# A change to a kernel

A Trainium2 kernel in raw Bass. Each change is traced through the code before it is run; then its result is given, and at the end why.

## The inputs

From the reference program:

~~~python
kernel_name = 'mk_sandwich_d1_jaxref_r2_2f6a4d'
~~~

The reference program's inputs, by name, type and shape:

~~~text
L0_attn_x: float32 [8, 1024, 512]
L0_attn_A: float32 [128, 128]
L0_attn_B_w: float32 [128, 512]
L0_attn_B_b: float32 [128]
L0_attn_C_w: float32 [512, 128]
L0_attn_C_b: float32 [512]
L0_attn_D_w: float32 [512, 512]
L0_attn_D_b: float32 [512]
L0_attn_s_w1: float32 [256, 512]
L0_attn_s_b1: float32 [256]
L0_attn_s_w2: float32 [128, 256]
L0_attn_s_b2: float32 [128]
L0_attn_g_w: float32 [512, 512]
L0_attn_g_b: float32 [512]
L0_ffn_Ws1: float32 [512, 256]
L0_ffn_Ws2: float32 [256, 512]
L0_ffn_W1: float32 [8, 512, 256]
L0_ffn_W2: float32 [8, 256, 512]
L0_ffn_Wr: float32 [512, 8]
~~~

## The kernel

This version passes the check below. Parts that the changes do not touch are left out, as marked.

~~~python
from contextlib import ExitStack
import concourse.bass as bass
from concourse import mybir
ALU = mybir.AluOpType
ACT = mybir.ActivationFunctionType
AX = mybir.AxisListType
F32 = mybir.dt.float32
F32R = mybir.dt.float32r
I32 = mybir.dt.int32
P = 128
EPS = 1e-5
def build(nc, x, A, AT, BwT, Bb, CwT, Cb, DwT, Db, s1T, s1b, s2T, s2b, gwT, gb, Ws1, Ws2, W1, W2, Wr, eye, out):
    NB, T, D = x.shape
    NS = A.shape[0]
    NE, _, FH = W1.shape
    KD = D // P
    KF = FH // P
    L = T // P
    MS = 4
    NM = L // MS
# ... lines 21 to 25 left out
    with ExitStack() as ctx:
        def sb(name, shape, dt=F32):
            return ctx.enter_context(nc.sbuf_tensor(name, shape, dt))
        def sem(name):
            return ctx.enter_context(nc.semaphore(name))
# ... lines 31 to 33 left out
        s2_w = pair("s2w", KF * NS)
# ... lines 35 to 38 left out
        f1_w = pair("f1w", KD * FH)
        RC = 2 * NE
        f2_hi = sb("f2w_hi", [P, KD * RC + KF * D], F32R)
        f2_lo = sb("f2w_lo", [P, KF * D], F32R)
        ones2 = sb("ones2", [P, P], F32R)
        bias_y = sb("bias_y", [P, D], F32R)
        bias_g = sb("bias_g", [P, D], F32R)
        xin = sb("xin", [P, L, D])
        xres = sb("xres", [P, L, D])
        work = sb("work", [P, L, D])
        xT_hi = sb("xT_hi", [P, L, KD, P], F32R)
        xT_lo = sb("xT_lo", [P, L, KD, P], F32R)
        x2T_hi = sb("x2T_hi", [P, MS, KD, P], F32R)
        x2T_lo = sb("x2T_lo", [P, MS, KD, P], F32R)
        h1_hi = sb("h1_hi", [P, KF, MS * P], F32R)
        h1_lo = sb("h1_lo", [P, KF, MS * P], F32R)
        h2_hi = sb("h2_hi", [P, KF, MS * P], F32R)
        h2_lo = sb("h2_lo", [P, KF, MS * P], F32R)
        hf = sb("hf", [P, 2, MS * P])
        sg = sb("sg", [P, MS * P])
        u = sb("u", [P, L, P])
        carry = sb("carry", [P, P + 1])
        hs_hi = sb("hs_hi", [P, 2, P], F32R)
        hs_lo = sb("hs_lo", [P, 2, P], F32R)
        POW = [1, 2, 3, 4, 5, 6, 7, 8, 16, 24, 32, 64, 96, 128, 256, 384, 512]
        apt = sb("apt", [P, len(POW), P])
        ident = sb("ident", [P, P])
        comb = sb("comb", [RC, NE])
        b_col = sb("b_col", [P, 4])
        negh = sb("negh", [P, MS])
        first_sigmoid = sb("first_sigmoid", [P, 1])
        st6 = sb("st6", [P, 4, 6])
        mv1 = sb("mv1", [P, L, 2])
        ve1 = sb("ve1", [P, L])
        rs1 = sb("rs1", [P, L])
        mvv = sb("mvv", [P, L, 2])
# ... lines 75 to 80 stand in the diff
        lgt = sb("lgt", [P, MS * NE])
        mx8 = sb("mx8", [P, MS, 8])
        dif = sb("dif", [P, NB * L])
        flag = sb("flag", [P, 4])
        flag_i = sb("flag_i", [P, 1], I32)
        TR = [ctx.enter_context(nc.psum_tensor(f"TR{i}", [P, 512], F32)) for i in range(2)]
        TM = [ctx.enter_context(nc.psum_tensor(f"TM{i}", [P, 512], F32)) for i in range(3)]
        FM = [ctx.enter_context(nc.psum_tensor(f"FM{i}", [P, 512], F32)) for i in range(2)]
        SC = ctx.enter_context(nc.psum_tensor("SC", [P, 512], F32))
        BODY = dict(g_done=L, scan_done=12, y_done=L, t_done=L, w1_done=NM * KF, r_done=NM, rt_done=NM, w2_done=L,
# ... lines 91 to 97 stand in the diff
                    l1_var=NM, xn_ok=L, ft_lo=L, h1_ok=NM * KF, h1hi_ok=NM * KF, u_ok=NM,
                    l1_rs=NM, h1lo_ok=NM * KF, xin_ld0=16, xin_ld1=16)
        S = {n: sem(n) for n in (*BODY, *PREP)}
        w_ld = {n: sem("ld_" + n) for n in ("a", "comb", "small", "s1", "b", "s2", "bias", "g", "d", "c", "f1", "f2", "r")}
        chain = sem("dve_chain")
        hi_ok = sem("weights_hi")
        lo_dve = sem("weights_lo_dve")
        lo_pool = sem("weights_lo_pool")
        pw_mm = sem("pw_mm")
        pw_cp = sem("pw_cp")
        last_out = sem("last_outs")
        last_st = sem("last_stores")
        exp_ok = sem("exp_ok")
        chain_end = sem("chain_end")
        flag_dve = sem("flag_dve")
        flag_pool = sem("flag_pool")
        flag_ok = sem("flag_ok")
        EDGE = {n: sem("routed_" + n) for n in (
            "x_in", "o_ok", "o_st", "w_in0", "w_in1", "w_free", "ws_in", "var", "rs", "xn", "tr", "xt", "lg", "d", "e",
            "pr", "h", "hr", "hr1", "y", "acc")}
        def body_at(name, b, i=0):
            k = BODY[name]
            return b * k + (k if k == 16 else i + 1)
        def prep_at(name, n, i=0):
            k = PREP[name]
            return n * k + (k if k == 16 else i + 1)
        xres_f = xres[:, :, :].rearrange("p a b -> p (a b)")
        work_f = work[:, :, :].rearrange("p a b -> p (a b)")
        brow, grow = u[:, 0:MS, :].rearrange("p a b -> p (a b)"), sg[:, :]
        PA = u[:, L - 2, :]
        PP = [u[:, L - 1, :], carry[:, 1:P + 1]]
        raw = {"s1": work_f[:, 0:KD * FH], "b": work_f[:, KD * FH:KD * (FH + NS)],
               "s2": u[:, MS:MS + KF, :].rearrange("p a b -> p (a b)"),
               "by": brow, "bg": grow,
               "g": xres_f[:, KD * D:2 * KD * D], "d": xres_f[:, 0:KD * D], "c": work_f[:, 3 * D:4 * D],
               "f1": work_f[:, 4 * D:4 * D + KD * FH], "f2": work_f[:, 6 * D:6 * D + KF * D],
               "r": lgt[:, :]}
        BIAS_ROWS = [(0, Cb, brow), (32, Cb, brow), (64, Db, brow), (96, Db, brow), (0, gb, grow), (32, gb, grow)]
        def kt(ap, n):
            return ap.rearrange("p (k n) -> p k n", n=n)
        R_hi = f2_hi[:, 0:KD * RC].rearrange("p (k c) -> p k c", c=RC)
        F2H = f2_hi[:, KD * RC:]
        PARTS = {"s1": s1_w, "b": b_w, "s2": s2_w, "by": (bias_y, bias_y), "bg": (bias_g, bias_g), "g": g_w, "d": d_w,
                 "c": c_w, "f1": f1_w}
# ... lines 142 to 148 left out
        def low_part(eng, name):
            eng.wait_ge(hi_ok, HI[name])
            return eng.tensor_tensor(PARTS[name][1], raw[name], PARTS[name][0].bitcast(F32), ALU.subtract)
# ... lines 152 to 179 left out
        def shift(name):
            return -1 if name in TAIL else 1 if name[0] in PREPS else 0
# ... lines 182 to 184 left out
        def before(ring, name, rep):
            size, order = ring
            i, back = order.index(name), 0
            while True:
# ... lines 189 to 193 left out
                if 0 <= rep + back + shift(order[i]) < NB:
# ... lines 195 to 203 left out
        def wait_free(eng, ring, name, b, rep, freed):
# ... lines 205 to 207 left out
            batch_of = b + (back + shift(prev))
            item = int(prev[1]) if len(prev) == 2 else KF * int(prev[1]) + int(prev[2])
# ... lines 210 to 215 left out
        HF_FREED = {"w": "h2lo_ok", "r": "rt_done", "h": "h1lo_ok"}
        NT = NB * L
        q_x1, q_xn, q_acc, q_o = (work[:, i, :] for i in range(4))
        q_xT = work[:, 4, :].rearrange("p (k n) -> p k n", n=P)
        q_h = [work[:, 5, i * FH:(i + 1) * FH].rearrange("p (f n) -> p f n", n=P) for i in range(2)]
        q_small = work[:, 6, :]
        q_mv, q_rs, q_d = q_small[:, 0:2], q_small[:, 2:3], q_small[:, 3:4]
        q_lg, q_mx, q_pr = q_small[:, 8:16], q_small[:, 16:24], q_small[:, 24:24 + NE]
        q_wr = xres[:, 0, 0:KD * NE].rearrange("p (k n) -> p k n", n=NE)
# ... lines 225 to 228 left out
        q_s1 = rows(xres, 2).rearrange("p (k n) -> p k n", n=FH)
        q_s2 = rows(xres, 4).rearrange("p (k n) -> p k n", n=D)
        x1_t = x1_dram.rearrange("b t d -> (b t) d")
        out_t = out.rearrange("b t d -> (b t) d")
        def take(eng, name, n=1):
            eng.wait_ge(EDGE[name], n)
            eng.sem_inc(EDGE[name], -n)
# ... lines 236 to 240 left out
        def _(eng):
# ... lines 242 to 254 left out
            for row, src, dst in BIAS_ROWS:
                eng.dma_start(dst[row:row + 1, :], src[None, :]).then_inc(w_ld["bias"], 16)
# ... lines 257 to 259 left out
            with nc.allow_non_contiguous_dma(reason="bias columns"):
# ... lines 261 to 271 left out
            def one_pass(b, rep):
                if rep + 1 < NB:
                    eng.wait_ge(S["ft_done"], prep_at("ft_done", b, L - 1))
                    for m in range(NM):
# ... lines 276 to 278 left out
                for m in range(NM):
                    js = slice(m * MS, (m + 1) * MS)
                    if rep > 0:
                        if m == NM - 1:
                            eng.wait_ge(S["out_ok"], body_at("out_ok", b - 1, L - 1))
                            eng.dma_start(out_v[b - 1][:, js, :], work[:, js, :]).then_inc(S[f"out_st{m}"], 16)
                        eng.wait_ge(S["x1_st" + str(m)], body_at("x1_st" + str(m), b - 1))
                        if m < NM - 1:
                            eng.wait_ge(S["out_ok"], body_at("out_ok", b - 1, m * MS + MS - 1))
                    eng.dma_start(xres[:, js, :], x_v[b][:, js, :]).then_inc(S[f"xres_ld{m}"], 16)
                for m in range(NM):
                    js = slice(m * MS, (m + 1) * MS)
                    eng.wait_ge(S["x1_ok"], body_at("x1_ok", b, m * MS + MS - 1))
                    eng.dma_start(x1_v[b][:, js, :], xres[:, js, :]).then_inc(S[f"x1_st{m}"], 16)
                for m in range(NM - 1):
                    js = slice(m * MS, (m + 1) * MS)
                    eng.wait_ge(S["out_ok"], body_at("out_ok", b, m * MS + MS - 1))
                    eng.dma_start(out_v[b][:, js, :], work[:, js, :]).then_inc(S[f"out_st{m}"], 16)
# ... lines 297 to 300 left out
            for j in range(MS, L):
                if j < L - 2:
                    eng.wait_ge(S["out_ok"], body_at("out_ok", NB - 1, j))
                else:
                    eng.wait_ge(last_out, j - (L - 2) + 1)
                eng.dma_start(out_v[NB - 1][:, j, :], work[:, j, :]).then_inc(last_st, 16)
# ... lines 307 to 309 left out
            for m in range(NM):
                eng.wait_ge(S[f"x1_st{m}"], body_at(f"x1_st{m}", NB - 1))
            with if_routed(eng):
# ... lines 313 to 315 left out
                eng.sem_inc(EDGE["w_free"], 2)
# ... lines 317 to 329 left out
        def _(eng):
# ... lines 331 to 334 left out
            def power(i):
                if i == 0:
                    eng.wait_ge(w_ld["a"], 3 * 16)
                else:
                    eng.wait_ge(pw_cp, i)
                _, lhsT, rhs = POWERS[i]
                eng.matmul(SC[:, 0:P], lhsT, rhs, start=True, stop=True).then_inc(pw_mm, 1)
            def scan_step(b, rep, i):
                if i == 0:
                    eng.wait_ge(S["u_ok"], prep_at("u_ok", b, NM - 1))
# ... lines 345 to 387 left out
            def T(b, rep, j):
                wait_free(eng, TR_RING, f"t{j}", b, rep, TR_FREED)
                eng.wait_ge(S["xn2_ok"], body_at("xn2_ok", b, j))
                transposes(tr_bank(f"t{j}"), work[:, j, :]).then_inc(S["t_done"], 1)
# ... lines 392 to 398 left out
            def W1f(b, rep, m, f):
                name = f"w{m}{f}"
                i = b + shift(name)
# ... lines 402 to 417 left out
            def RT(b, rep, m):
                i = b + shift(f"r{m}")
# ... lines 420 to 425 left out
            def W2(b, rep, j):
                m, s = divmod(j, MS)
                i = b + shift(f"z{j}")
                if s == 0:
                    eng.wait_ge(S["h2hi_ok"], body_at("h2hi_ok", i, KF * m + KF - 1))
                    eng.wait_ge(S["h2lo_ok"], body_at("h2lo_ok", i, KF * m + KF - 1))
# ... lines 432 to 435 left out
                for f in range(KF):
                    c = slice(s * P, (s + 1) * P)
                    r = mm3(z_bank(rep, j)[:, :], (h2_hi[:, f, c], h2_lo[:, f, c]),
                            (F2H[:, f * D:(f + 1) * D], f2_lo[:, f * D:(f + 1) * D]), f == 0, f == KF - 1)
# ... lines 440 to 459 left out
            def SG(b, rep, m):
                wait_free(eng, FM_RING, f"s{m}", b, rep, FM_FREED)
                ps = fm_bank(f"s{m}")[:, :]
                for f in range(KF):
                    hi, lo = [w[:, f * NS:(f + 1) * NS] for w in s2_w]
                    eng.wait_ge(S["h1hi_ok"], prep_at("h1hi_ok", b + 1, KF * m + f))
                    eng.matmul(ps, hi, h1_hi[:, f, :], start=(f == 0), stop=False)
                    eng.matmul(ps, lo, h1_hi[:, f, :], start=False, stop=False)
                    eng.wait_ge(S["h1lo_ok"], prep_at("h1lo_ok", b + 1, KF * m + f))
                    r = eng.matmul(ps, hi, h1_lo[:, f, :], start=False, stop=(f == KF - 1))
# ... lines 470 to 568 left out
            for i in range(6):
                power(i)
            FT(*a, 0)
            power(6)
            FT(*a, 1)
            power(7)
            FT(*a, 2)
            power(8)
            FT(*a, 3)
            power(9)
            power(10)
            parts_of("s1", lo_pool, LO_POOL)
            H(*a, 0, 0)
            power(11)
            H(*a, 0, 1)
            power(12)
            FT(*a, 4)
            power(13)
            parts_of("b", lo_dve, LO_DVE)
            B(*a, 0)
            power(14)
            FT(*a, 5)
            power(15)
            parts_of("s2", lo_dve, LO_DVE)
            SG(*a, 0)
            power(16)
            FT(*a, 6)
            power(17)
            FT(*a, 7)
            power(18)
            power(19)
            H(*a, 1, 0)
            power(20)
            H(*a, 1, 1)
            power(21)
            B(*a, 1)
            power(22)
            SG(*a, 1)
            power(23)
# ... lines 608 to 622 left out
            for f in range(KF):
# ... lines 624 to 628 left out
            def routed_ffn(w1, w2):
                for f in range(KF):
# ... lines 631 to 635 left out
                for f in range(KF):
                    r = eng.matmul(TM[1][:, :], q_h[1][:, f, :], w2[:, f, :], start=(f == 0), stop=(f == KF - 1))
                r.then_inc(EDGE["y"], 1)
                take(eng, "acc")
            with if_routed(eng):
                take(eng, "ws_in", 48)
                with eng.Fori(0, NT) as t:
# ... lines 643 to 649 left out
                    routed_ffn(q_s1, q_s2)
                    with eng.Fori(0, NE // 2) as e:
                        for s in range(2):
                            take(eng, f"w_in{s}", 32)
                            routed_ffn(q_w1[s], q_w2[s])
                            eng.sem_inc(EDGE["w_free"], 1)
        @block.scalar
        def _(eng):
            def high_part(name):
                load = "bias" if name in ("by", "bg") else name
                eng.wait_ge(w_ld[load], 16 * (len(BIAS_ROWS) if load == "bias" else 1))
                eng.activation(PARTS[name][0], raw[name], ACT.Copy).then_inc(hi_ok, 1)
            def copy_power(i):
                eng.wait_ge(pw_mm, i + 1)
                eng.activation(POWERS[i][0], SC[:, 0:P], ACT.Copy).then_inc(pw_cp, 1)
            def gate(b, rep, j):
                eng.wait_ge(S["g_done"], body_at("g_done", b, j))
                if j % MS == 0 and rep > 0:
                    m = j // MS
                    eng.wait_ge(S[f"out_st{m}"], body_at(f"out_st{m}", b - 1))
                elif rep == 0 and j in (0, 2, 3, 4):
                    eng.wait_ge(*{0: (lo_pool, LO_POOL["s1"]), 2: (lo_dve, LO_DVE["b"]), 3: (lo_pool, LO_POOL["c"]),
                                  4: (lo_pool, LO_POOL["f2"])}[j])
                eng.activation(work[:, j, :], tm_bank(f"g{j}")[:, :], ACT.Sigmoid).then_inc(S["gate_ok"], 1)
            def hs(b, rep, j):
                if j < L - 1:
                    eng.wait_ge(S["scan_ok"], body_at("scan_ok", b, 5 + j))
                if j >= 2:
                    eng.wait_ge(S["y_done"], body_at("y_done", b, j - 2))
                src = u[:, j, :] if j < L - 1 else carry[:, 1:P + 1]
                eng.activation(hs_hi[:, j % 2, :], src, ACT.Copy).then_inc(S["hs_hi_ok"], 1)
            def t_hi(b, rep, j):
                eng.wait_ge(S["t_done"], body_at("t_done", b, j))
                if j == 0 and rep > 0:
                    eng.wait_ge(S["r_done"], body_at("r_done", b - 1, NM - 1))
                elif j % MS == 0 and j:
# ... lines 686 to 691 stand in the diff
                    eng.wait_ge(S["y_done"], body_at("y_done", b, j))
                eng.activation(xT_hi[:, j, :, :], ft_bank(rep, j)[:, :].rearrange("p (k n) -> p k n", n=P), ACT.Copy)\
                   .then_inc(S["ft_hi"], 1)
            def hidden(b, rep, m, f):
                name = f"w{m}{f}"
                i = b + shift(name)
                eng.wait_ge(S["w1_done"], body_at("w1_done", i, KF * m + f))
                wait_free(eng, HF_RING, name, b, rep, HF_FREED)
                eng.activation(hf_row(name), fm_bank(name)[:, :], ACT.Relu).then_inc(S["relu_ok"], 1)
                eng.wait_ge(S["relu_ok"], body_at("relu_ok", i, KF * m + f))
                eng.activation(hf_row(name), hf_row(name), ACT.Square).then_inc(S["sq_ok"], 1)
            def lg(b, rep, m):
                name = f"r{m}"
                eng.wait_ge(S["r_done"], body_at("r_done", b + shift(name), m))
                wait_free(eng, HF_RING, name, b, rep, HF_FREED)
                eng.activation(hf_row(name)[0:RC, :], fm_bank(name)[0:RC, :], ACT.Copy).then_inc(S["lg_ok"], 1)
            def sig(b, rep, m, f):
                name = f"h{m}{f}"
                eng.wait_ge(S["h_done"], prep_at("h_done", b + 1, KF * m + f))
                wait_free(eng, HF_RING, name, b, rep, HF_FREED)
                eng.activation(hf_row(name), fm_bank(name)[:, :], ACT.Sigmoid, bias=b_col[:, f:f + 1])\
                   .then_inc(S["sig_ok"], 1)
            def s_gate(b, rep, m):
                eng.wait_ge(S["s_done"], prep_at("s_done", b + 1, m))
                if m or rep >= 0:
                    eng.wait_ge(S["u_ok"], prep_at("u_ok", b + 1 if m else b, (m - 1) % NM))
                eng.activation(sg[:, :], fm_bank(f"s{m}")[:, :], ACT.Sigmoid, bias=b_col[:, 2:3])\
                   .then_inc(S["s_ok"], 1)
            def zn(b, rep, j):
                eng.wait_ge(S["z_nm"], body_at("z_nm", b + shift(f"z{j}"), j))
                eng.activation(work[:, j, :], z_bank(rep, j)[:, :], ACT.Identity, bias=nmz[:, j:j + 1],
                               scale=rsz[:, j:j + 1]).then_inc(S["zn_ok"], 1)
            def tail_and_scan(b, rep):
                a = (b, rep)
                tail = rep > 0
                gate(*a, 0)
                if tail:
                    hidden(*a, 1, 0)
                    hidden(*a, 1, 1)
                gate(*a, 1)
                if tail:
                    lg(*a, 1)
                    zn(*a, 4)
                gate(*a, 2)
                if tail:
                    zn(*a, 5)
                hs(*a, 0)
                hs(*a, 1)
                if tail:
                    zn(*a, 6)
                gate(*a, 3)
                if tail:
                    zn(*a, 7)
            def body(b, rep):
                a = (b, rep)
                prep = rep + 1 < NB
                hs(*a, 2)
                gate(*a, 4)
                hs(*a, 3)
# ... lines 751 to 771 stand in the diff
                t_hi(*a, 3)
# ... lines 773 to 789 stand in the diff
                    zn(*a, 2)
                    sig(*a, 1, 1)
                    zn(*a, 3)
                    t_hi(*a, 7)
# ... lines 794 to 801 stand in the diff
                    t_hi(*a, 7)
                    zn(*a, 1)
                    zn(*a, 2)
            eng.wait_ge(lo_pool, LO_POOL["constants"])
            eng.activation(first_sigmoid[:, :], negh[:, 0:1], ACT.Sigmoid)
            a = (-1, -1)
            for i in range(5):
                copy_power(i)
            high_part("s1")
            copy_power(5)
            for j in range(MS):
                ft_hi(*a, j)
                copy_power(6 + j)
            copy_power(10)
            high_part("b")
            high_part("s2")
            high_part("by")
            high_part("bg")
            high_part("g")
            eng.wait_ge(w_ld["small"], 3 * 16)
            sig(*a, 0, 0)
            copy_power(11)
            sig(*a, 0, 1)
            copy_power(12)
            ft_hi(*a, 4)
            copy_power(13)
            high_part("d")
            copy_power(14)
            ft_hi(*a, 5)
            copy_power(15)
            eng.wait_ge(lo_dve, LO_DVE["biases"])
            s_gate(*a, 0)
            copy_power(16)
            ft_hi(*a, 6)
            copy_power(17)
            ft_hi(*a, 7)
# ... lines 838 to 861 left out
            eng.wait_ge(S["top_ok"], body_at("top_ok", NB - 1, NM - 1))
# ... lines 863 to 882 left out
        def _(eng):
            def link(ins):
                ins.then_inc(chain, 1)
                eng.wait_ge(chain, 1)
                eng.sem_inc(chain, -1)
            def stats(src, i, mv):
                link(eng.bn_stats(st6[:, i, :], src))
                link(eng.bn_aggr(mv, st6[:, i, :]))
# ... lines 891 to 897 left out
                    eng.tensor_scalar(ve1[:, js], mv1[:, js, 1], EPS, None, ALU.add).then_inc(S["l1_var"], 1)
            def ln1_norm(n, j):
                eng.wait_ge(S["l1_rs"], prep_at("l1_rs", n, j // MS))
                eng.tensor_scalar(xin[:, j, :], xin[:, j, :], mv1[:, j, 0:1], rs1[:, j:j + 1],
                                  ALU.subtract, ALU.mult).then_inc(S["xn_ok"], 1)
            def scan_add(b, rep, i):
                eng.wait_ge(S["scan_done"], body_at("scan_done", b, i))
                if i == 0:
                    if rep > 0:
                        eng.wait_ge(S["hs_hi_ok"], body_at("hs_hi_ok", b - 1, L - 1))
                    r = eng.tensor_tensor(carry[:, 1:P + 1], SC[:, 0:P], u[:, L - 1, :], ALU.add)
                elif i <= 4:
                    s = 4 ** (i - 1)
                    r = eng.tensor_tensor(carry[:, 1 + s:P + 1], SC[:, s:P], carry[:, 1 + s:P + 1], ALU.add)
                else:
                    j = i - 5
                    r = eng.tensor_tensor(u[:, j, :], SC[:, 0:P], u[:, j, :], ALU.add)
                r.then_inc(S["scan_ok"], 1)
            def hs_low(b, rep, j):
                eng.wait_ge(S["hs_hi_ok"], body_at("hs_hi_ok", b, j))
                src = u[:, j, :] if j < L - 1 else carry[:, 1:P + 1]
                eng.tensor_tensor(hs_lo[:, j % 2, :], src, hs_hi[:, j % 2, :].bitcast(F32), ALU.subtract)\
                   .then_inc(S["hs_lo_ok"], 1)
            def attn(b, rep, j):
                eng.wait_ge(S["y_done"], body_at("y_done", b, j))
                eng.wait_ge(S["gate_ok"], body_at("gate_ok", b, j))
                eng.tensor_tensor(work[:, j, :], tm_bank(f"y{j}")[:, :], work[:, j, :], ALU.mult)\
                   .then_inc(S["v_ok"], 1)
                eng.wait_ge(S["v_ok"], body_at("v_ok", b, j))
                stats(work[:, j, :], 1, mvv[:, j, :])
                eng.tensor_scalar(rsv[:, j:j + 1], mvv[:, j, 1:2], EPS, None, ALU.add).then_inc(S["v_var"], 1)
            def attn_norm(b, rep, j):
                eng.wait_ge(S["v_rs"], body_at("v_rs", b, j))
                eng.tensor_scalar(work[:, j, :], work[:, j, :], mvv[:, j, 0:1], rsv[:, j:j + 1],
                                  ALU.subtract, ALU.mult).then_inc(S["vn_ok"], 1)
            def x1_stats(b, rep, j):
# ... lines 934 to 943 stand in the diff
            def t_low(b, rep, j):
                eng.wait_ge(S["t_hi"], body_at("t_hi", b, j))
                low_of(x2T_lo[:, j % MS, :, :], tr_bank(f"t{j}"), x2T_hi[:, j % MS, :, :]).then_inc(S["t_lo"], 1)
            def ft_low(b, rep, j):
                eng.wait_ge(S["ft_hi"], prep_at("ft_hi", b + 1, j))
                low_of(xT_lo[:, j, :, :], ft_bank(rep, j), xT_hi[:, j, :, :]).then_inc(S["ft_lo"], 1)
            def h1(b, rep, m, f):
                name, i = f"h{m}{f}", KF * m + f
                h = hf_row(name)
                eng.wait_ge(S["sig_ok"], prep_at("sig_ok", b + 1, i))
                eng.scalar_tensor_tensor(out=h, in0=fm_bank(name)[:, :], scalar=b_col[:, f:f + 1], in1=h,
                                         op0=ALU.add, op1=ALU.mult).then_inc(S["h1_ok"], 1)
                eng.wait_ge(S["h1_ok"], prep_at("h1_ok", b + 1, i))
                if m or rep >= 0:
                    eng.wait_ge(S["s_done"], prep_at("s_done", b + 1 if m else b, (m - 1) % NM))
                eng.tensor_copy(h1_hi[:, f, :], h).then_inc(S["h1hi_ok"], 1)
            def u_of(b, rep, m):
                eng.wait_ge(S["s_ok"], prep_at("s_ok", b + 1, m))
                eng.wait_ge(S["b_done"], prep_at("b_done", b + 1, m))
                if rep >= 0:
                    eng.wait_ge(S["hs_hi_ok"], body_at("hs_hi_ok", b, min(m * MS + MS - 1, L - 2)))
                js = slice(m * MS, (m + 1) * MS)
                eng.scalar_tensor_tensor(out=u[:, js, :].rearrange("p a b -> p (a b)"), in0=fm_bank(f"b{m}")[:, :],
                                         scalar=b_col[:, 3:4], in1=sg[:, :], op0=ALU.add, op1=ALU.mult)\
                   .then_inc(S["u_ok"], 1)
            def h2(b, rep, m, f):
                name = f"w{m}{f}"
                i = b + shift(name)
                eng.wait_ge(S["sq_ok"], body_at("sq_ok", i, KF * m + f))
                if m:
                    eng.wait_ge(S["w2_done"], body_at("w2_done", i, m * MS - 1))
                elif rep > 0:
                    eng.wait_ge(S["w2_done"], body_at("w2_done", i - 1, L - 1))
                eng.tensor_copy(h2_hi[:, f, :], hf_row(name)).then_inc(S["h2hi_ok"], 1)
            def top(b, rep, m):
                i = b + shift(f"r{m}")
                eng.wait_ge(S["rt_done"], body_at("rt_done", i, m))
                link(eng.tensor_copy(lgt[:, :], fm_bank(f"r{m}")[:, 0:MS * NE]))
                for s in range(MS):
                    r = eng.max(mx8[:, s, :], lgt[:, s * NE:(s + 1) * NE])
                r.then_inc(S["top_ok"], 1)
                eng.wait_ge(S["top_ok"], body_at("top_ok", i, m))
                link(eng.tensor_tensor(dif[:, bass.ds(i * L + m * MS, MS)], mx8[:, :, 1], mx8[:, :, 0], ALU.subtract))
            def z_stats(b, rep, j):
                i = b + shift(f"z{j}")
# ... lines 989 to 999 stand in the diff
                scan_add(*a, 0)
                scan_add(*a, 1)
                scan_add(*a, 2)
                if tail:
                    h2(*a, 1, 0)
                if prep:
                    ln1_stats(b + 1, 0)
                scan_add(*a, 3)
                if prep:
                    ln1_stats(b + 1, 1)
                scan_add(*a, 4)
                if tail:
                    h2(*a, 1, 1)
                scan_add(*a, 5)
                if prep:
                    ln1_stats(b + 1, 2)
                scan_add(*a, 6)
                if prep:
                    ln1_stats(b + 1, 3)
                scan_add(*a, 7)
                if tail:
# ... lines 1021 to 1034 stand in the diff
                    z_stats(*a, 6)
                scan_add(*a, 11)
                hs_low(*a, 1)
# ... lines 1038 to 1050 stand in the diff
                if prep:
                    for j in range(MS):
                        ln1_norm(b + 1, j)
            def body(b, rep):
                a = (b, rep)
                prep = rep + 1 < NB
                attn(*a, 0)
                hs_low(*a, 2)
                attn_norm(*a, 0)
                attn(*a, 1)
# ... lines 1061 to 1074 stand in the diff
                    ft_low(*a, 1)
                attn(*a, 3)
# ... lines 1077 to 1083 stand in the diff
                    ft_low(*a, 2)
                attn(*a, 4)
                hs_low(*a, 6)
                if prep:
# ... lines 1088 to 1094 stand in the diff
                hs_low(*a, 7)
                t_low(*a, 2)
                if prep:
                    h1(*a, 0, 0)
                x1_stats(*a, 4)
# ... lines 1100 to 1106 stand in the diff
                if prep:
                    ft_low(*a, 4)
                    u_of(*a, 0)
# ... lines 1110 to 1116 stand in the diff
                attn(*a, 7)
                if prep:
                    ft_low(*a, 6)
# ... lines 1120 to 1126 stand in the diff
                    x1_stats(*a, 7)
# ... lines 1128 to 1161 stand in the diff
            eng.memset(ones2[:, :].bitcast(F32), 1.0).then_inc(lo_dve, 1)
            a = (-1, -1)
            for j in range(MS):
                ln1_stats(0, j)
            for j in range(MS):
                ln1_norm(0, j)
            ft_low(*a, 0)
            ft_low(*a, 1)
            ln1_stats(0, 4)
            ft_low(*a, 2)
            ft_low(*a, 3)
            ln1_stats(0, 5)
            ln1_stats(0, 6)
            ln1_stats(0, 7)
            low_part(eng, "b").then_inc(lo_dve, 1)
            low_part(eng, "s2").then_inc(lo_dve, 1)
            eng.wait_ge(w_ld["small"], 3 * 16)
            h1(*a, 0, 0)
            ln1_norm(0, 4)
            h1(*a, 0, 1)
            for j in range(MS + 1, L):
                ln1_norm(0, j)
            ft_low(*a, 4)
            eng.wait_ge(hi_ok, HI["bg"])
            for row, _, raw_row in BIAS_ROWS:
                if row % 64:
                    dst = (bias_y if raw_row is brow else bias_g)[row:row + 1, :]
                    r = eng.tensor_tensor(dst, raw_row[row:row + 1, :], dst.bitcast(F32), ALU.subtract)
            r.then_inc(lo_dve, 1)
            ft_low(*a, 5)
            u_of(*a, 0)
            ft_low(*a, 6)
            ft_low(*a, 7)
            h1(*a, 1, 0)
            h1(*a, 1, 1)
            eng.wait_ge(pw_mm, 23)
            u_of(*a, 1)
            tail_and_scan(0, 0)
            eng.wait_ge(lo_pool, LO_POOL["r"])
            body(0, 0)
            with eng.Fori(1, NB - 1) as b:
                tail_and_scan(b, 1)
                body(b, 1)
# ... lines 1205 to 1218 stand in the diff
            eng.reciprocal(dif[:, :], dif[:, :]).then_inc(flag_dve, 1)
            eng.wait_ge(flag_dve, 2)
# ... lines 1221 to 1227 stand in the diff
            eng.wait_ge(flag_pool, 1)
            eng.tensor_copy(flag_i[:, :], flag[:, 1:2]).then_inc(flag_ok, 1)
            def routed_norm(dst, src):
                link(eng.bn_stats(st6[:, 0, :], src))
                link(eng.bn_aggr(q_mv, st6[:, 0, :]))
                eng.tensor_scalar(q_rs, q_mv[:, 1:2], EPS, None, ALU.add).then_inc(EDGE["var"], 1)
                take(eng, "rs")
                return eng.tensor_scalar(dst, src, q_mv[:, 0:1], q_rs, ALU.subtract, ALU.mult)
            with if_routed(eng):
                with eng.Fori(0, NT) as t:
                    take(eng, "x_in", 16)
                    routed_norm(q_xn, q_x1).then_inc(EDGE["xn"], 1)
                    take(eng, "lg")
                    link(eng.tensor_copy(q_lg, SC[:, 0:NE]))
                    link(eng.max(q_mx, q_lg))
                    eng.tensor_tensor(q_d, q_mx[:, 1:2], q_mx[:, 0:1], ALU.subtract).then_inc(EDGE["d"], 1)
                    take(eng, "e")
                    link(eng.tensor_scalar(q_d, q_d, 1.0, None, ALU.add))
                    link(eng.reciprocal(q_d, q_d))
                    link(eng.tensor_scalar(q_d, q_d, 1.0, None, ALU.is_ge))
                    link(eng.tensor_scalar(q_pr, q_lg, q_mx[:, 0:1], q_d, ALU.is_equal, ALU.mult))
                    eng.memset(flag[:, 2:3], 0.0).then_inc(EDGE["pr"], 1)
                    take(eng, "y")
                    link(eng.tensor_copy(q_acc, TM[1][:, :]))
                    eng.sem_inc(EDGE["acc"], 1)
                    with eng.Fori(0, NE) as e:
                        take(eng, "y")
                        link(eng.scalar_tensor_tensor(out=q_acc, in0=TM[1][:, :], scalar=q_pr[:, bass.ds(e, 1)],
                                                      in1=q_acc, op0=ALU.mult, op1=ALU.add))
                        eng.sem_inc(EDGE["acc"], 1)
                    link(routed_norm(q_xn, q_acc))
                    eng.tensor_tensor(q_o, q_xn, q_x1, ALU.add).then_inc(EDGE["o_ok"], 1)
        @block.gpsimd
        def _(eng):
            eng.memset(brow, 0.0)
            eng.memset(grow, 0.0)
            eng.memset(negh[:, :], -0.5).then_inc(lo_pool, 1)
# ... lines 1265 to 1270 stand in the diff
                power(rs1[:, js], ve1[:, js], MS).then_inc(S["l1_rs"], 1)
            def v_rs(b, j):
                eng.wait_ge(S["v_var"], body_at("v_var", b, j))
                power(rsv[:, j:j + 1], rsv[:, j:j + 1], 1).then_inc(S["v_rs"], 1)
# ... lines 1275 to 1283 stand in the diff
                    eng.wait_ge(S[f"xres_ld{m}"], body_at(f"xres_ld{m}", b))
                eng.wait_ge(S["vn_ok"], body_at("vn_ok", b, j))
                eng.tensor_tensor(xres[:, j, :], work[:, j, :], xres[:, j, :], ALU.add).then_inc(S["x1_ok"], 1)
            def outs(b, j):
                eng.wait_ge(S["zn_ok"], body_at("zn_ok", b, j))
                eng.tensor_tensor(work[:, j, :], work[:, j, :], xres[:, j, :], ALU.add).then_inc(S["out_ok"], 1)
            def h1_low(n, m, f):
                name, i = f"h{m}{f}", KF * m + f
                eng.wait_ge(S["h1hi_ok"], prep_at("h1hi_ok", n, i))
                eng.tensor_tensor(h1_lo[:, f, :], hf_row(name), h1_hi[:, f, :].bitcast(F32),
                                  ALU.subtract).then_inc(S["h1lo_ok"], 1)
            def h2_low(b, m, f):
                name, i = f"w{m}{f}", KF * m + f
                eng.wait_ge(S["h2hi_ok"], body_at("h2hi_ok", b, i))
                eng.tensor_tensor(h2_lo[:, f, :], hf_row(name), h2_hi[:, f, :].bitcast(F32),
                                  ALU.subtract).then_inc(S["h2lo_ok"], 1)
            def tail(b, ln1):
                h2_low(b, 1, 0)
                h2_low(b, 1, 1)
                if ln1 is None and b == NB - 1:
                    outs(b, 3)
                z_rs(b, 4)
                z_rs(b, 5)
                outs(b, 4)
                z_rs(b, 6)
                if ln1 is not None:
                    ln1_rs(ln1, 0)
                outs(b, 5)
                z_rs(b, 7)
                if ln1 is not None or b == NB - 2:
                    outs(b, 6)
                    outs(b, 7)
                if ln1 is not None:
                    ln1_rs(ln1, 1)
            def body(b, rep):
                prep = rep + 1 < NB
                v_rs(b, 0)
                x1(b, 0)
                for j in range(1, L):
                    v_rs(b, j)
                    if j == 5 and prep:
                        h1_low(b + 1, 0, 0)
                    x1_rs(b, j - 1)
# ... lines 1327 to 1333 left out
                x1_rs(b, 7)
                z_rs(b, 0)
                z_rs(b, 1)
# ... lines 1337 to 1339 left out
                z_rs(b, 2)
                outs(b, 1)
                outs(b, 2)
                z_rs(b, 3)
# ... lines 1344 to 1359 left out
            with eng.Fori(1, NB - 1) as b:
                tail(b - 1, b + 1)
                body(b, 1)
            tail(NB - 2, None)
            body(NB - 1, NB - 1)
            tail(NB - 1, None)
            eng.wait_ge(flag_dve, 4)
            eng.partition_all_reduce(flag[:, 1:2], flag[:, 0:1], P, bass.bass_isa.ReduceOp.max).then_inc(flag_pool, 1)
            with if_routed(eng):
                with eng.Fori(0, 2 * NT) as t:
                    take(eng, "var")
                    power(q_rs, q_rs, 1).then_inc(EDGE["rs"], 1)
# ... lines 1372 to 1394 left out
~~~

## The check

Each version is built for the chip and then run in the instruction-level simulator with its race detector on. The run must end, and the outputs must be finite and agree with the reference within bounds. A version can fail by a data race, a semaphore race, a deadlock, NaN or inf, wrong values, a read of memory that it has not written, or a refusal by the build. The simulator fills memory that was never written with NaN and refuses most reads of bytes that still belong to an earlier tile.

## Change 1, to the kernel above

~~~diff
--- before.py
+++ after.py
@@ -75,6 +75,7 @@
         rsv = sb("rsv", [P, L])
         mvx = sb("mvx", [P, L, 2])
         rsx = sb("rsx", [P, L])
+        nmx = sb("nmx", [P, L])
         mvz = sb("mvz", [P, L, 2])
         rsz = sb("rsz", [P, L])
         nmz = sb("nmz", [P, L])
@@ -91,7 +92,7 @@
                     gate_ok=L, hs_hi_ok=L, t_hi=L, relu_ok=NM * KF, sq_ok=NM * KF, lg_ok=NM, zn_ok=L,
                     scan_ok=12, hs_lo_ok=L, v_ok=L, v_var=L, vn_ok=L, x1_var=L, xn2_ok=L, t_lo=L, h2hi_ok=NM * KF,
                     z_var=L, z_nm=L, top_ok=NM,
-                    v_rs=L, x1_ok=L, x1_rs=L, h2lo_ok=NM * KF, z_rs=L, out_ok=L,
+                    v_rs=L, x1_ok=L, x1_rs=L, x1_nm=L, h2lo_ok=NM * KF, z_rs=L, out_ok=L,
                     xres_ld0=16, xres_ld1=16, x1_st0=16, x1_st1=16, out_st0=16, out_st1=16)
         PREP = dict(ft_done=L, h_done=NM * KF, b_done=NM, s_done=NM,
                     ft_hi=L, sig_ok=NM * KF, s_ok=NM,
@@ -686,6 +687,10 @@
                     eng.wait_ge(S["r_done"], body_at("r_done", b, j // MS - 1))
                 eng.activation(x2T_hi[:, j % MS, :, :], tr_bank(f"t{j}")[:, :].rearrange("p (k n) -> p k n", n=P),
                                ACT.Copy).then_inc(S["t_hi"], 1)
+            def x1_norm(b, rep, j):
+                eng.wait_ge(S["x1_nm"], body_at("x1_nm", b, j))
+                eng.activation(work[:, j, :], xres[:, j, :], ACT.Identity, bias=nmx[:, j:j + 1], scale=rsx[:, j:j + 1])\
+                   .then_inc(S["xn2_ok"], 1)
             def ft_hi(b, rep, j):
                 eng.wait_ge(S["ft_done"], prep_at("ft_done", b + 1, j))
                 if rep >= 0:
@@ -751,21 +756,25 @@
                 gate(*a, 5)
                 if prep:
                     ft_hi(*a, 0)
+                x1_norm(*a, 0)
                 hs(*a, 4)
                 t_hi(*a, 0)
                 gate(*a, 6)
                 if prep:
                     ft_hi(*a, 1)
+                x1_norm(*a, 1)
                 hs(*a, 5)
                 t_hi(*a, 1)
                 gate(*a, 7)
                 if prep:
                     ft_hi(*a, 2)
+                x1_norm(*a, 2)
                 hs(*a, 6)
                 if prep:
                     ft_hi(*a, 3)
                 hs(*a, 7)
                 t_hi(*a, 2)
+                x1_norm(*a, 3)
                 if prep:
                     sig(*a, 0, 0)
                     sig(*a, 0, 1)
@@ -773,17 +782,22 @@
                 if prep:
                     ft_hi(*a, 4)
                     s_gate(*a, 0)
+                x1_norm(*a, 4)
+                if prep:
                     ft_hi(*a, 5)
                 hidden(*a, 0, 0)
+                x1_norm(*a, 5)
                 if prep:
                     ft_hi(*a, 6)
                 if prep:
                     hidden(*a, 0, 1)
                     ft_hi(*a, 7)
+                    x1_norm(*a, 6)
                     lg(*a, 0)
                     t_hi(*a, 4)
                     zn(*a, 0)
                     t_hi(*a, 5)
+                    x1_norm(*a, 7)
                     zn(*a, 1)
                     sig(*a, 1, 0)
                     t_hi(*a, 6)
@@ -794,8 +808,10 @@
                     s_gate(*a, 1)
                 else:
                     hidden(*a, 0, 1)
+                    x1_norm(*a, 6)
                     lg(*a, 0)
                     t_hi(*a, 4)
+                    x1_norm(*a, 7)
                     t_hi(*a, 5)
                     t_hi(*a, 6)
                     zn(*a, 0)
@@ -934,10 +950,6 @@
                 eng.wait_ge(S["x1_ok"], body_at("x1_ok", b, j))
                 stats(xres[:, j, :], 2, mvx[:, j, :])
                 eng.tensor_scalar(rsx[:, j:j + 1], mvx[:, j, 1:2], EPS, None, ALU.add).then_inc(S["x1_var"], 1)
-            def x1_norm(b, rep, j):
-                eng.wait_ge(S["x1_rs"], body_at("x1_rs", b, j))
-                eng.tensor_scalar(work[:, j, :], xres[:, j, :], mvx[:, j, 0:1], rsx[:, j:j + 1],
-                                  ALU.subtract, ALU.mult).then_inc(S["xn2_ok"], 1)
             def low_of(dst, bank, hi):
                 return eng.tensor_tensor(dst, bank[:, :].rearrange("p (k n) -> p k n", n=P), hi.bitcast(F32),
                                          ALU.subtract)
@@ -989,11 +1001,6 @@
                 eng.wait_ge(S["w2_done"], body_at("w2_done", i, j))
                 stats(z_bank(rep, j)[:, :], 3, mvz[:, j, :])
                 eng.tensor_scalar(rsz[:, j:j + 1], mvz[:, j, 1:2], EPS, None, ALU.add).then_inc(S["z_var"], 1)
-            def z_shift(b, rep, j):
-                i = b + shift(f"z{j}")
-                eng.wait_ge(S["z_rs"], body_at("z_rs", i, j))
-                eng.scalar_tensor_tensor(out=nmz[:, j:j + 1], in0=mvz[:, j, 0:1], scalar=-1.0, in1=rsz[:, j:j + 1],
-                                         op0=ALU.mult, op1=ALU.mult).then_inc(S["z_nm"], 1)
             def tail_and_scan(b, rep):
                 a = (b, rep)
                 tail, prep = rep > 0, rep + 1 < NB
@@ -1021,14 +1028,10 @@
                     z_stats(*a, 4)
                 if prep:
                     ln1_stats(b + 1, 4)
-                if tail:
-                    z_shift(*a, 4)
                 scan_add(*a, 8)
                 if tail:
                     z_stats(*a, 5)
                 scan_add(*a, 9)
-                if tail:
-                    z_shift(*a, 5)
                 scan_add(*a, 10)
                 hs_low(*a, 0)
                 if tail:
@@ -1038,13 +1041,9 @@
                 if prep:
                     ln1_stats(b + 1, 5)
                 if tail:
-                    z_shift(*a, 6)
                     z_stats(*a, 7)
                 if prep:
                     ln1_stats(b + 1, 6)
-                if tail:
-                    z_shift(*a, 7)
-                if prep:
                     ln1_stats(b + 1, 7)
                 if tail:
                     top(*a, 1)
@@ -1061,14 +1060,12 @@
                 hs_low(*a, 3)
                 x1_stats(*a, 0)
                 attn_norm(*a, 1)
-                x1_norm(*a, 0)
                 if prep:
                     ft_low(*a, 0)
                 attn(*a, 2)
                 hs_low(*a, 4)
                 x1_stats(*a, 1)
                 attn_norm(*a, 2)
-                x1_norm(*a, 1)
                 t_low(*a, 0)
                 if prep:
                     ln1_norm(b + 1, 4)
@@ -1077,7 +1074,6 @@
                 hs_low(*a, 5)
                 x1_stats(*a, 2)
                 attn_norm(*a, 3)
-                x1_norm(*a, 2)
                 t_low(*a, 1)
                 if prep:
                     ln1_norm(b + 1, 5)
@@ -1088,7 +1084,6 @@
                     ft_low(*a, 3)
                 x1_stats(*a, 3)
                 attn_norm(*a, 4)
-                x1_norm(*a, 3)
                 if prep:
                     ln1_norm(b + 1, 6)
                 attn(*a, 5)
@@ -1100,7 +1095,6 @@
                 if prep:
                     h1(*a, 0, 1)
                 attn_norm(*a, 5)
-                x1_norm(*a, 4)
                 if prep:
                     ln1_norm(b + 1, 7)
                 t_low(*a, 3)
@@ -1110,7 +1104,6 @@
                 attn(*a, 6)
                 x1_stats(*a, 5)
                 attn_norm(*a, 6)
-                x1_norm(*a, 5)
                 if prep:
                     ft_low(*a, 5)
                 h2(*a, 0, 0)
@@ -1120,7 +1113,6 @@
                 x1_stats(*a, 6)
                 h2(*a, 0, 1)
                 attn_norm(*a, 7)
-                x1_norm(*a, 6)
                 if prep:
                     ft_low(*a, 7)
                 if prep:
@@ -1128,34 +1120,25 @@
                     t_low(*a, 4)
                     z_stats(*a, 0)
                     z_stats(*a, 1)
-                    z_shift(*a, 0)
-                    x1_norm(*a, 7)
-                    z_shift(*a, 1)
                     t_low(*a, 5)
                     top(*a, 0)
                     h1(*a, 1, 0)
                     z_stats(*a, 2)
                     t_low(*a, 6)
-                    z_shift(*a, 2)
                     z_stats(*a, 3)
                     h1(*a, 1, 1)
-                    z_shift(*a, 3)
                     t_low(*a, 7)
                     u_of(*a, 1)
                 else:
                     t_low(*a, 4)
                     x1_stats(*a, 7)
                     t_low(*a, 5)
-                    x1_norm(*a, 7)
                     z_stats(*a, 0)
                     t_low(*a, 6)
-                    z_shift(*a, 0)
                     z_stats(*a, 1)
                     t_low(*a, 7)
-                    z_shift(*a, 1)
                     top(*a, 0)
                     z_stats(*a, 2)
-                    z_shift(*a, 2)
                     z_stats(*a, 3)
             eng.memset(carry[:, 0:1], 0.0)
             eng.memset(flag[:, 0:1], 0.0)
@@ -1205,14 +1188,11 @@
             tail_and_scan(NB - 1, NB - 1)
             body(NB - 1, NB - 1)
             h2(NB, NB, 1, 0)
-            z_shift(NB - 1, NB - 1, 3)
             h2(NB, NB, 1, 1)
             top(NB, NB, 1)
             eng.memset(flag[:, 1:2], 0.0).then_inc(chain_end, 1)
             for j in range(MS, L):
                 z_stats(NB, NB, j)
-                if j > MS:
-                    z_shift(NB, NB, j - 1)
             eng.wait_ge(exp_ok, 1)
             eng.tensor_scalar(dif[:, :], dif[:, :], 1.0, None, ALU.add).then_inc(flag_dve, 1)
             eng.wait_ge(flag_dve, 1)
@@ -1221,7 +1201,6 @@
             eng.tensor_scalar(dif[:, :], dif[:, :], 1.0, None, ALU.is_ge).then_inc(flag_dve, 1)
             eng.wait_ge(flag_dve, 3)
             eng.tensor_reduce(flag[:, 0:1], dif[:, :], AX.X, ALU.max).then_inc(flag_dve, 1)
-            z_shift(NB, NB, L - 1)
             for j in (L - 2, L - 1):
                 eng.wait_ge(S["zn_ok"], body_at("zn_ok", NB - 1, j))
                 eng.tensor_tensor(work[:, j, :], work[:, j, :], xres[:, j, :], ALU.add).then_inc(last_out, 1)
@@ -1265,6 +1244,8 @@
             eng.wait_ge(lo_pool, LO_POOL["constants"])
             def power(dst, src, n):
                 return eng.tensor_tensor(dst, src, negh[:, 0:n], ALU.pow)
+            def minus_shift(dst, mean, rs):
+                return eng.tensor_scalar(dst, mean, rs, -1.0, ALU.mult, ALU.mult)
             def ln1_rs(n, m):
                 eng.wait_ge(S["l1_var"], prep_at("l1_var", n, m))
                 js = slice(m * MS, (m + 1) * MS)
@@ -1275,9 +1256,11 @@
             def x1_rs(b, j):
                 eng.wait_ge(S["x1_var"], body_at("x1_var", b, j))
                 power(rsx[:, j:j + 1], rsx[:, j:j + 1], 1).then_inc(S["x1_rs"], 1)
+                minus_shift(nmx[:, j:j + 1], mvx[:, j, 0:1], rsx[:, j:j + 1]).then_inc(S["x1_nm"], 1)
             def z_rs(b, j):
                 eng.wait_ge(S["z_var"], body_at("z_var", b, j))
                 power(rsz[:, j:j + 1], rsz[:, j:j + 1], 1).then_inc(S["z_rs"], 1)
+                minus_shift(nmz[:, j:j + 1], mvz[:, j, 0:1], rsz[:, j:j + 1]).then_inc(S["z_nm"], 1)
             def x1(b, j):
                 if j % MS == 0:
                     m = j // MS
~~~

### Trace

1. The diff, hunk by hunk.
- SBUF: `nmx` [P, L] is added, 32 bytes per partition if L = 8.
- BODY: `x1_nm=L` is added; `x1_rs` and `z_rs` remain.
- Scalar: `x1_norm` now waits on `x1_nm`, reads `xres`, `nmx` and `rsx`, writes `work[:, j, :]` and increments `xn2_ok`. Eight calls enter each branch of `body`.
- Vector: `x1_norm` is removed with its `x1_rs` wait. `z_shift` is removed with its `z_rs` wait and `z_nm` increment, along with all calls.
- Vector `tail_and_scan`: two `if prep` blocks merge, so `ln1_stats` 6 and 7 are adjacent.
- GpSimd: `minus_shift` is added. `x1_rs` and `z_rs` each issue power, then `minus_shift`, incrementing `x1_nm` or `z_nm`.

2. Is the arithmetic the same? Before: (x - mean) * rs. After: rs * x + nmx, with nmx = mean * rs * -1. That agrees up to rounding. `z_shift` computed (mean * -1) * rs, the same value. The activation form is func(scale * in + bias), with [P,1] bias and scale, as `zn` already uses it. The values agree when the operands are fresh.

3. Are the new operands legal? `minus_shift` is a tensor_scalar on GpSimd: [P,1] input from `mvx` or `mvz`, pointer scalar from `rsx` or `rsz`, immediate -1.0, all fp32 in SBUF. It touches no PSUM. The Scalar engine reads `xres` and writes `work`, both SBUF. This closes.

4. Who writes the inputs of `minus_shift`? For j = 0, `x1_stats` writes `mvx[:, 0, :]` by a linked `bn_aggr`, then `rsx[:, 0:1]` = var + EPS with `.then_inc(S["x1_var"], 1)`. GpSimd waits for `x1_var` at b*L + 1, so the mean and the variance are ordered. It then issues `power(rsx[:, j:j + 1], rsx[:, j:j + 1], 1).then_inc(S["x1_rs"], 1)`, followed directly by `minus_shift(nmx[:, j:j + 1], mvx[:, j, 0:1], rsx[:, j:j + 1])`. The second reads the column that the first writes. Is there a wait between them? None is printed: `x1_rs` is incremented to b*L + 1 and GpSimd does not wait for it. The former waiter, on Vector, was removed.

5. Does GpSimd queue order supply the edge? The Trainium skill's GPSIMD Engine Reference says that instruction completion gates only what waits on the semaphore and does not hold back the next Pool instruction. The hazard it measures is a reader of partitions owned by a different core. Here each core reads its own 16 partitions, so that measured silicon case is not exactly this one. The page gives no promise that a pointer scalar is fetched after the preceding write lands; it states only that write completion means data has landed in SBUF. Program order is therefore not completion order here.

6. How does the kernel treat same-engine reads elsewhere? After GpSimd's own memset of `negh`, it executes `eng.wait_ge(lo_pool, LO_POOL["constants"])` before any power reads `negh`. Scalar waits on `relu_ok` between Relu and Square, although both are its own. Vector puts `link` or a self-wait between dependent operations. The new pair has no such edge, under a checker that looks for unordered accesses. Batch 0, j = 0, already meets it; j = 4 in a middle batch and j = 7 in the last repeat it.

7. `z_rs` has the same shape. For j = 0, power writes `rsz[:, 0:1]` and increments `z_rs`, then `minus_shift` reads `rsz[:, 0:1]` and increments `z_nm`, again with no intervening wait. The old `z_shift` had `eng.wait_ge(S["z_rs"], ...)`, which covered it across engines. For j = 7 in the final tail nothing differs.

8. Does Scalar see completed `rsx` through `x1_nm` alone? Its wait proves completion of `minus_shift`. With in-order completion that would cover power for Scalar, but it cannot repair the read inside `minus_shift`, which happens before `x1_nm` rises.

9. Does the moved write of `work[:, j, :]` race? Pool's `x1` read `work` and posted `x1_ok`; Vector waited for that in `x1_stats`, posted `x1_var`, and Pool followed with `x1_nm`. The write therefore follows the read. `T` waits on `xn2_ok` before reading `work`. `xres` is not reloaded before `out_ok`, which descends from `zn_ok`, later on Scalar than `x1_norm`. These close.

10. Reuse of columns across batches: could `rsx`, `mvx` or `nmx` of batch b+1 overwrite live values? Vector's new write needs `x1_ok` of b+1, which descends through `vn_ok` and `v_ok` from `gate_ok` of b+1. That gate follows the `out_st` chain for m, hence `out_ok`, `zn_ok` and the transposes that needed `xn2_ok` of b. The old readers are finished.

11. Does the Scalar order deadlock? `x1_norm(0)` stands after hs(3); Vector reaches `x1_stats(0)` after `hs_low(3)`, and Pool's `x1_rs(0)` follows `v_rs(1)`, fed by the earlier `attn(1)`. For j = 3, `x1_stats(3)` lies behind `hs_low(6)` and `ft_low(3)`; Scalar issued hs(6), `ft_hi(3)` and `t_hi(2)` before `x1_norm(3)`. For j = 5, Vector needs `sig(0,1)` and `s_gate(0)`, both earlier on Scalar. For j = 7, with prep, `zn(0)` precedes it; Pool passes `x1_rs(7)` before `z_rs(0)`, and `x1_stats(7)` needs no later Scalar work. In the last batch `x1_stats(7)` follows `t_low(4)`, fed by `t_hi(4)`, before `x1_norm(7)`. No printed cycle appears; the PE order is in left-out lines.

12. At the end, `z_stats(NB, NB, j)` posts `z_var` for 4 to 7. Pool's final tail calls `z_rs` for each before waiting for `flag_dve` 4, so removing the final Vector `z_shift` calls creates no hang.

13. Ranking: the pair power then `minus_shift`, on `rsx` and again on `rsz`, is a read after write on GpSimd without a completion wait, present on every schedule from batch 0. No competing failure was found. The remaining doubt is whether GpSimd's same-core order counts as ordering; the kernel's own self-wait for `negh` speaks against that. The forecast is a data race.

Verdict before the run: it fails with a data race (chance of passing: 14 in 100).

### Result

The version failed with a data race.

~~~text
RaceCondition: Single-core race (core 0)
READ(rsx) without proper synchronization with prior op WRITE(rsx) which is Pool instruction #27, but this READ is only synchronized with Pool instructions through #25.
Prior Instruction I-4755 :  PL TensorTensor wait:S[x1_var]>=1 out=[dt.float32@rsx_set:[[8, 128], [1, 1]]] in=[dt.float32@rsx_set:[[8, 128], [1, 1]], dt.float32@negh_set:[[4, 128], [1, 1]]] op=AluOpType.pow  update:S[x1_rs]++1
Current Instruction I-4756 :  PL TensorScalarPtr out=[dt.float32@nmx_set:[[8, 128], [1, 1]]] in=[dt.float32@mvx_set:[[16, 128], [1, 1]], dt.float32@rsx_set:[[8, 128], [1, 1]], -1] op0=AluOpType.mult reverse0=False op1=AluOpType.mult reverse1=False apply_transpose=False is_tensor_scalar_addr=False is_scalar_tensor_tensor=False is_tensor_tensor_scan=False negate_second_output=False  update:S[x1_nm]++1
~~~

## Why change 1 failed

Another version passed the same check. Against the failing version:

~~~diff
--- before.py
+++ after.py
@@ -92,7 +92,7 @@
                     gate_ok=L, hs_hi_ok=L, t_hi=L, relu_ok=NM * KF, sq_ok=NM * KF, lg_ok=NM, zn_ok=L,
                     scan_ok=12, hs_lo_ok=L, v_ok=L, v_var=L, vn_ok=L, x1_var=L, xn2_ok=L, t_lo=L, h2hi_ok=NM * KF,
                     z_var=L, z_nm=L, top_ok=NM,
-                    v_rs=L, x1_ok=L, x1_rs=L, x1_nm=L, h2lo_ok=NM * KF, z_rs=L, out_ok=L,
+                    v_rs=L, x1_ok=L, x1_nm=L, h2lo_ok=NM * KF, out_ok=L,
                     xres_ld0=16, xres_ld1=16, x1_st0=16, x1_st1=16, out_st0=16, out_st1=16)
         PREP = dict(ft_done=L, h_done=NM * KF, b_done=NM, s_done=NM,
                     ft_hi=L, sig_ok=NM * KF, s_ok=NM,
@@ -101,6 +101,7 @@
         S = {n: sem(n) for n in (*BODY, *PREP)}
         w_ld = {n: sem("ld_" + n) for n in ("a", "comb", "small", "s1", "b", "s2", "bias", "g", "d", "c", "f1", "f2", "r")}
         chain = sem("dve_chain")
+        pool_chain = sem("pool_chain")
         hi_ok = sem("weights_hi")
         lo_dve = sem("weights_lo_dve")
         lo_pool = sem("weights_lo_pool")
@@ -1244,6 +1245,10 @@
             eng.wait_ge(lo_pool, LO_POOL["constants"])
             def power(dst, src, n):
                 return eng.tensor_tensor(dst, src, negh[:, 0:n], ALU.pow)
+            def link(ins):
+                ins.then_inc(pool_chain, 1)
+                eng.wait_ge(pool_chain, 1)
+                eng.sem_inc(pool_chain, -1)
             def minus_shift(dst, mean, rs):
                 return eng.tensor_scalar(dst, mean, rs, -1.0, ALU.mult, ALU.mult)
             def ln1_rs(n, m):
@@ -1255,11 +1260,11 @@
                 power(rsv[:, j:j + 1], rsv[:, j:j + 1], 1).then_inc(S["v_rs"], 1)
             def x1_rs(b, j):
                 eng.wait_ge(S["x1_var"], body_at("x1_var", b, j))
-                power(rsx[:, j:j + 1], rsx[:, j:j + 1], 1).then_inc(S["x1_rs"], 1)
+                link(power(rsx[:, j:j + 1], rsx[:, j:j + 1], 1))
                 minus_shift(nmx[:, j:j + 1], mvx[:, j, 0:1], rsx[:, j:j + 1]).then_inc(S["x1_nm"], 1)
             def z_rs(b, j):
                 eng.wait_ge(S["z_var"], body_at("z_var", b, j))
-                power(rsz[:, j:j + 1], rsz[:, j:j + 1], 1).then_inc(S["z_rs"], 1)
+                link(power(rsz[:, j:j + 1], rsz[:, j:j + 1], 1))
                 minus_shift(nmz[:, j:j + 1], mvz[:, j, 0:1], rsz[:, j:j + 1]).then_inc(S["z_nm"], 1)
             def x1(b, j):
                 if j % MS == 0:
~~~

`x1_rs` on Pool issues `power(rsx[:, j:j + 1], ...)`, which increments `x1_rs`, and then `minus_shift`, which takes the same `rsx` column as its pointer scalar. Nothing between the two waits for the first to complete. The message shows exactly this: I-4755 writes `rsx` as Pool instruction #27, and I-4756 reads it while synchronized with Pool only through #25.

In the kernel before the change the first readers of both columns were on Vector. `x1_norm` there began with `eng.wait_ge(S["x1_rs"], ...)`, and `z_shift` with the matching `z_rs` wait. The change moved the shift to Pool and dropped both waits. `z_rs` has the same gap on `rsz`; the run stopped before reporting it.

The repair wraps both powers in `link`, so each increments `pool_chain`, Pool waits for 1 and then takes it back before `minus_shift`. That is a real completion wait, so it cures the race. Removing the unused `x1_rs` and `z_rs` semaphores is only cleanup.

The deciding rule comes from the message: Pool program order does not count as synchronization. On a chip harm is unclear. All operands cover the same 128 partitions, so each Q7 core reads only its own results. The Trainium skill's GPSIMD reference measures stale reads across different cores.

The trace in hindsight. Step 4 found the pair and the missing wait, and step 6 gave the kernel's own practice as support. Step 1 is false in "Eight calls enter each branch of `body`": six calls are common to both paths and two stand in each branch, so eight run per pass and ten are written. The result settles the doubt of steps 5 and 13: the checker does not accept Pool order as an edge for `rsx`. The `rsz` pair of step 7 was not run to a report; the passing version links it as well. The pass also shows, for the simulator, that the new Scalar order of step 11 does not hang there; that step rested partly on left-out TensorE lines.

To carry over. When a computation moves to the engine that produces its operand, check that the consumer's old cross-engine wait is replaced by a completion wait on that same engine, pointer scalars included.
